# A change to a kernel

A Trainium2 kernel in raw Bass. Each change is traced through the code before it is run; then its result is given, and at the end why.

## The inputs

The reference program's inputs, by name, type and shape:

~~~text
L0_attn_a_x: float32 [1, 4096, 256]
L0_attn_a_Wq: float32 [256, 256]
L0_attn_a_Wk: float32 [256, 256]
L0_attn_a_Wv: float32 [256, 256]
L0_attn_a_Wo: float32 [256, 256]
L0_attn_a_bo: float32 [256]
L0_attn_a_denom_bias: float32 [1, 16, 1, 1]
L0_attn_b_q_proj_weight: float32 [256, 256]
L0_attn_b_k_proj_weight: float32 [256, 256]
L0_attn_b_v_proj_weight: float32 [256, 256]
L0_attn_b_o_proj_weight: float32 [256, 256]
L0_ffn_phi_w: float32 [2048, 256]
L0_ffn_phi_b: float32 [2048]
L0_ffn_expert_w: float32 [64, 256, 256]
L0_ffn_expert_b: float32 [64, 256]
~~~

## The kernel

This version passes the check below. Parts that the changes do not touch are left out, as marked.

~~~python
from contextlib import ExitStack, contextmanager
import concourse.bass as bass
from concourse import mybir
F32 = mybir.dt.float32
BF16 = mybir.dt.bfloat16
F16 = mybir.dt.float16
U32 = mybir.dt.uint32
ALU = mybir.AluOpType
ACT = mybir.ActivationFunctionType
AX = mybir.AxisListType
P = 128
N, D = 4096, 256
T = N // P
DC = D // P
HEADS, HD = 16, 16
SCALE = float(HD) ** -0.5
EPS = 1e-5
NEG = -3.0e38
BANK = 512
ROWS = 3 * HD
ROWS_M = ROWS + 3
# ... lines 22 to 24 left out
VW = HD + 1
G = N // BANK
KB = BANK // P
SLOTS, NE, PS = 2048, 64, 32
# ... lines 29 to 36 left out
def phase_of(nc, tag):
    sems = []
    def sem(name):
        sems.append(nc.alloc_semaphore(f"{tag}_{name}"))
        return sems[-1]
    with ExitStack() as ctx:
        yield ctx, sem, lambda name, shape, dt=F32: ctx.enter_context(nc.sbuf_tensor(f"{tag}_{name}", shape, dt))
    nc.clear_and_free_semaphores(sems)
    nc.all_engine_barrier(sem_only=True)
def wait(eng, sem, value):
    if isinstance(value, int) and value <= 0:
        return
    eng.wait_ge(sem, value)
class Scales:
# ... lines 51 to 54 left out
    def make(self, dve, flat, gathered_at, chain, gathered):
        dve.tensor_reduce(self.top[:, :], flat, AX.X, ALU.max).then_inc(chain, 1)
        dve.tensor_reduce(self.bottom[:, :], flat, AX.X, ALU.min).then_inc(chain, 1)
# ... lines 58 to 62 left out
        dve.tensor_reduce(self.top[:, :], gathered_at, AX.X, ALU.max).then_inc(chain, 1)
# ... lines 64 to 66 left out
        dve.tensor_scalar(self.power[:, :].bitcast(U32), self.largest[:, :].bitcast(U32), 0x7F800000, None,
                          ALU.bitwise_and).then_inc(chain, 1)
        dve.wait_ge(chain, 7)
        dve.reciprocal(self.inverse[:, :], self.power[:, :]).then_inc(chain, 1)
        dve.wait_ge(chain, 8)
        return 8
    def gather(self, pe, m, at, chain, gathered):
        pe.wait_ge(chain, 4)
        pe.matmul(at, self.spread[:, :], m.ident[:, :], start=True, stop=True).then_inc(gathered, 1)
    def cut(self, dve, flat, parts, done):
        dve.tensor_scalar(parts[:, 0, :], flat, self.scale[:, 0:1], None, ALU.mult).then_inc(done, 1)
        dve.wait_ge(done, 1)
        dve.scalar_tensor_tensor(parts[:, 1, :], flat, self.scale[:, 0:1], parts[:, 0, :],
                                 ALU.mult, ALU.subtract).then_inc(done, 1)
def load_and_cut(nc, m, ps, x_in, phi_in, pb_in, phi_parts, pb_parts, qk_weights):
    with phase_of(nc, "cut") as (ctx, sem, sb):
        phi, parts = sb("phi", [P, DC, SLOTS]), sb("parts", [P, 2, DC, SLOTS], F16)
        row, rest = sb("row", [1, SLOTS]), sb("rest", [1, SLOTS])
        bparts = sb("bparts", [1, 3, SLOTS], BF16)
# ... lines 86 to 91 stand in the diff
        row_cut = sem("row_cut")
        stored = sem("stored")
        wqk, wtop, wspread = sb("wqk", [P, 4, DC * D]), sb("wtop", [P, 4]), sb("wspread", [P, 4, P])
        wpower = sb("wpower", [P, 4])
        w_loaded, w_chain, w_gathered = sem("w_loaded"), sem("w_chain"), sem("w_gathered")
        block = ctx.enter_context(nc.Block())
        phi_f, parts_f = phi[:, :, :].rearrange("p c e -> p (c e)"), parts[:, :, :, :].rearrange("p i c e -> p i (c e)")
        @block.sync
        def _(sp):
            sp.dma_start(phi[:, :, :], phi_in.rearrange("(c p) e -> p c e", p=P)).then_inc(loaded, 16)
            sp.dma_start(row[:, :], pb_in.rearrange("(a s) -> a s", a=1)).then_inc(row_loaded, 16)
            for i, wi in enumerate(qk_weights):
                sp.dma_start(wqk[:, i, :].rearrange("p (c o) -> p c o", c=DC),
                             wi.rearrange("(c p) o -> p c o", p=P)).then_inc(w_loaded, 16)
            sp.dma_start(m.x[:, :, :], x_in.rearrange("a (t p) d -> p (a t) d", p=P)).then_inc(x_loaded, 16)
            for part in range(2):
                sp.wait_ge(phi_cut, part + 1)
# ... lines 109 to 114 stand in the diff
        def _(pool):
            pool.wait_ge(cleared, 1)
# ... lines 117 to 124 stand in the diff
                                         (m.sameneg[:, :].rearrange("p (a c) -> p a c", a=4), [[0, 4], [-1, 32]], -1.0)):
                    pool.wait_ge(built, n)
                    pool.affine_select(out=t, in_=t, pattern=pattern, compare_op=ALU.not_equal,
                                       fill=fill, base=-32 * j, channel_multiplier=1).then_inc(built, 1)
                    n += 1
            pool.wait_ge(built, n)
        @block.tensor
        def _(pe):
            pe.wait_ge(built, 1)
            scales.gather(pe, m, ps[:, 0:P], chain, gathered)
            pe.wait_ge(w_chain, 2)
            for i in range(4):
                mm = pe.matmul(ps[:, BANK + i * P:BANK + (i + 1) * P], wspread[:, i, :], m.ident[:, :], start=True, stop=True)
            mm.then_inc(w_gathered, 1)
        @block.vector
        def _(dve):
            for t in (m.ident, m.identb, m.identh, m.mask_qk, m.same, m.sameneg):
                dve.memset(t[:, :], 0.0)
            dve.memset(m.onesb[:, :], 1.0).then_inc(cleared, 1)
# ... lines 144 to 151 left out
            dve.tensor_reduce(wtop[:, :], wqk[:, :, :], AX.X, ALU.max, apply_absolute_value=True).then_inc(w_chain, 1)
# ... lines 153 to 166 left out
            dve.tensor_reduce(wtop[:, :], ps[:, BANK:2 * BANK].rearrange("p (i n) -> p i n", i=4), AX.X, ALU.max).then_inc(w_chain, 1)
# ... lines 168 to 180 left out
def transposed(nc, ps, tag, src, dst, after=None):
    jobs = [(tg, c) for tg in range(T // 4) for c in range(DC)]
    def pe_part(pe, ident, ready, filled, act_copied, dve_copied, cut=False):
        for i, (tg, c) in enumerate(jobs):
            ready(pe, 4 * tg + 4)
            if i >= 4:
                if cut:
                    pe.wait_ge(dve_copied, i - 3)
                else:
                    wait(pe, act_copied if i % 2 == 0 else dve_copied, (i - 4) // 2 + 1)
            for k in range(4):
                mm = pe.transpose(ps[:, (i % 4) * BANK + k * P:(i % 4) * BANK + (k + 1) * P],
                                  src[:, 4 * tg + k, c * P:(c + 1) * P], ident)
            mm.then_inc(filled, 1)
# ... lines 195 to 200 left out
def layernorm(nc, m, ps, tag, xln, xlnT, by_token=None, loads=()):
    cut = by_token is not None
    GT = 4
    with phase_of(nc, tag) as (ctx, sem, sb):
        stats, mv = sb("stats", [P, T, 6]), sb("mv", [P, T, 2])
        ve, sd, rs = sb("ve", [P, T]), sb("sd", [P, T]), sb("rs", [P, T])
# ... lines 207 to 212 left out
        jobs = [(tg, c) for tg in range(T // 4) for c in range(DC)]
# ... lines 214 to 226 left out
        def _(dve):
            def statistics(g):
# ... lines 229 to 234 left out
                dve.tensor_scalar(group(ve, g), mv[:, GT * g:GT * (g + 1), 1], EPS, None, ALU.add).then_inc(ve_done, 1)
# ... lines 236 to 257 left out
            GROUPS = T // GT
# ... lines 259 to 267 left out
        def _(act):
# ... lines 269 to 272 left out
            for g in range(T // GT):
                if g + 1 < T // GT:
# ... lines 275 to 285 left out
        def _(pool):
            if cut:
                for g in range(T // GT):
# ... lines 289 to 294 left out
def project_qkv(nc, m, ps, tag, xlnT, v, layer, wq, wk, wv, parts_q, parts_k):
    HALF = N // 2
    NB = HALF // BANK
    with phase_of(nc, tag) as (ctx, sem, sb):
        w = [sb(f"w{i}", [P, DC, D]) for i in range(3)]
        cut = sb("cut", [P, 2, 2, HALF], F16)
# ... lines 301 to 321 left out
        def _(pe):
            n = 0
            for j, (i, oc, hf) in enumerate(jobs):
                if oc == 0 and hf == 0:
                    pe.wait_ge(w_loaded[i], 16)
                for b in range(NB):
                    wait(pe, low, n - 3)
                    for c in range(DC):
                        mm = pe.matmul(ps[:, (n % 4) * BANK:(n % 4 + 1) * BANK], w[i][:, c, oc * P:(oc + 1) * P],
                                       xlnT[:, c, hf * HALF + b * BANK:hf * HALF + (b + 1) * BANK],
                                       start=(c == 0), stop=(c == DC - 1))
                    mm.then_inc(made, 1)
                    n += 1
            pe.wait_ge(w_loaded[2], 16)
            for t in range(T):
                wait(pe, v_kept, t - 3)
                for c in range(DC):
                    mm = pe.matmul(ps[:, (4 + t % 4) * BANK:(4 + t % 4) * BANK + D], xlnT[:, c, t * P:(t + 1) * P],
                                   w[2][:, c, :], start=(c == 0), stop=(c == DC - 1))
                mm.then_inc(v_made, 1)
        @block.scalar
        def _(act):
            n = 0
            for j, (i, oc, hf) in enumerate(jobs):
                scale = m.qk_scale[:, 2 * layer + i:2 * layer + i + 1]
                wait(act, stored[j % 2], 32 * (j // 2))
# ... lines 348 to 352 left out
            for t in range(T):
# ... lines 354 to 357 left out
        def _(pool):
            pool.memset(v[:, :, :, HD:VW], 1.0)
        @block.vector
        def _(dve):
            n = 0
            for j, (i, oc, hf) in enumerate(jobs):
                scale = m.qk_scale[:, 2 * layer + i:2 * layer + i + 1]
                for b in range(NB):
                    dve.wait_ge(high, n + 1)
                    dve.scalar_tensor_tensor(cut[:, j % 2, 1, b * BANK:(b + 1) * BANK], ps[:, (n % 4) * BANK:(n % 4 + 1) * BANK],
                                             scale, cut[:, j % 2, 0, b * BANK:(b + 1) * BANK],
                                             ALU.mult, ALU.subtract).then_inc(low, 1)
                    n += 1
QUADS = HEADS // 4
UNITS = [(quad, g) for quad in range(QUADS) for g in (range(G) if quad % 2 == 0 else range(G - 1, -1, -1))]
def key_blocks(g):
    whole, last = list(range(KB * g)), [KB * g + d for d in range(KB)]
    if g == 0:
        return last
    return [kb for j in range(KB) for kb in (*whole[j * g:j * g + 1], last[KB - 1 - j], *whole[j * g + 1:(j + 1) * g])]
# ... lines 378 to 386 stand in the diff
    u, kb = STEPS[s]
    return BANK - P * max(0, kb - KB * UNITS[u][1])
def is_diagonal(s):
    u, kb = STEPS[s]
    return kb >= KB * UNITS[u][1]
def score_items(u):
    g = UNITS[u][1]
    return [("S", u, 2 * pair + h, t, c, min(BANK, P * (KB * g + t + 1) - BANK * c))
            for t in range(KB) for c in range(g + 1) for pair in range(2) for h in (1, 0)]
def lead_line():
    ends = [4 * KB * sum(UNITS[w][1] + 1 for w in range(u + 1)) for u in range(NU)]
    first = [4 * FIRST_STEP[u] for u in range(NU)]
    points = [(0, ends[1])] + [(first[u] - PLACE_LAG, ends[u]) for u in range(2, NU)]
    line, at = [ends[1]], 0
    while points[at][0] < points[-1][0]:
        x, y = points[at]
        best = max(range(at + 1, len(points)), key=lambda i: (points[i][1] - y) / (points[i][0] - x))
        x1, y1 = points[best]
        line += [-(-(y1 - y) * (n - x) // (x1 - x)) + y for n in range(x + 1, x1 + 1)]
        at = best
    return line + [ends[-1]] * (4 * NS + 1 - len(line))
def ring_schedule():
    scores = [what for u in range(NU) for what in score_items(u)]
    line = lead_line()
    after = [[] for _ in range(4 * NS + 1)]
    made, cuts, turn = 0, [], 0
    def put(tile, upto, moved):
        nonlocal made
        while made < upto:
            after[tile].append(scores[made])
            u = scores[made][1]
            made += 1
            moved += 1
            if made == len(scores) or scores[made][1] != u:
                cuts.append((u, tile, moved))
        return moved
    moved = put(0, len(score_items(0)) + MAXIMA_LAG, 0)
    after[0].append(("M", cuts.pop(0)[0]))
    put(0, line[0], moved)
    for tile in range(0, 4 * NS, 2):
# ... lines 427 to 442 stand in the diff
MAXIMA_AFTER = [ITEM_STEP[RING_ITEMS[LAST_SCORE[u]]] for u in range(NU)]
PLACED = 8
def attention(nc, m, ps, tag, layer, v, attn, parts_q, parts_k, denom_bias):
    with phase_of(nc, tag) as (ctx, sem, sb):
        q = [[sb(f"q{i}{j}", [P, N], F16) for j in range(2)] for i in range(2)]
# ... lines 448 to 454 stand in the diff
        m3 = [sb(f"m3_{i}", [P, 4, 3, KB], F16) for i in range(2)]
        mt = [sb(f"mt_{i}", [4 * 3 * KB, P], F16) for i in range(4)]
        minus = sb("minus", [3, N], F16)
        den, rden = sb("den", [P, KB, 4]), sb("rden", [P, KB, 4])
        dbias = sb("dbias", [P, HEADS])
        ST, RING = 0, ST_RING * BANK
        OUT = ps[:, 7 * BANK:8 * BANK]
        set_up = sem("set_up")
        db_loaded, db_ready = sem("db_loaded"), sem("db_ready")
        p_loaded = [sem("p_loaded0"), sem("p_loaded1")]
        minus_placed = sem("minus_placed")
        ring_ready, ring_read = sem("ring_ready"), sem("ring_read")
        m_full = sem("m_full")
        m_chain = sem("m_chain")
        m_cut = sem("m_cut")
        m_placed = [sem(f"m_placed{i}") for i in range(PLACED)]
        st_ready, pt_ready = sem("st_ready"), sem("pt_ready")
        masked = sem("masked")
        pv_done = sem("pv_done")
        o_copied = sem("o_copied")
        d_chain = sem("d_chain")
# ... lines 476 to 482 stand in the diff
                loaded = p_loaded[quad % 2]
                for h in range(4):
                    r, rows = 64 * (h % 2), slice((4 * quad + h) * HD, (4 * quad + h + 1) * HD)
                    qt, kt = q[quad % 2][h // 2], k[quad % 2][h // 2]
                    sp.dma_start(qt[r:r + HD, :], parts_q[0, rows, :]).then_inc(loaded, 16)
                    sp.dma_start(kt[r:r + 2 * HD, :], parts_k[:, rows, :]).then_inc(loaded, 16)
                    sp.dma_start(qt[r + HD:r + 3 * HD, :], parts_q[:, rows, :]).then_inc(loaded, 16)
                    sp.dma_start(kt[r + 2 * HD:r + 3 * HD, :], parts_k[0, rows, :]).then_inc(loaded, 16)
            def place(u):
                quad, g = UNITS[u]
                sp.wait_ge(ring_read, ITEM_AT["M", u] + 1)
                for h in range(4):
                    r = 64 * (h % 2) + ROWS
                    sp.dma_start(q[quad % 2][h // 2][r:r + 3, g * BANK:(g + 1) * BANK],
                                 mt[u % 4][3 * KB * h:3 * KB * (h + 1), :]
                                 ).then_inc(m_placed[u % PLACED], 16)
            if denom_bias is not None:
                sp.dma_start(dbias[:, :], denom_bias.rearrange("a h b c -> (a b c) h").partition_broadcast(P)
# ... lines 501 to 503 left out
            for i in range(2):
                for j in range(2):
                    for r in (ROWS, 64 + ROWS):
# ... lines 507 to 509 left out
            for quad in range(2, QUADS):
                over = FIRST_STEP[G * (quad - 1)]
                while placed < NU and ITEM_STEP["M", placed] < over:
                    place(placed)
                    placed += 1
                sp.wait_ge(st_ready, 4 * over)
                load(quad)
            for u in range(placed, NU):
                place(u)
            for i, s in enumerate(m_placed):
                sp.wait_ge(s, 64 * (NU // PLACED))
        @block.gpsimd
        def _(pool):
            pool.memset(minus[:, :], -1.0 / M_SCALE).then_inc(set_up, 1)
            def cut_maxima(u):
                pool.wait_ge(m_full, u + 1)
                if u >= 2:
                    pool.wait_ge(ring_ready, ITEM_AT["M", u - 2] + 1)
                parts = m3[u % 2]
                pool.tensor_scalar(mscaled[:, :, :], mfull[u % 2][:, :, :], M_SCALE, None, ALU.mult).then_inc(m_chain, 1)
                pool.wait_ge(m_chain, 4 * u + 1)
                pool.tensor_copy(parts[:, :, 0, :], mscaled[:, :, :]).then_inc(m_chain, 1)
                pool.wait_ge(m_chain, 4 * u + 2)
                pool.tensor_tensor(mrest[:, :, :], mscaled[:, :, :], parts[:, :, 0, :], ALU.subtract).then_inc(m_chain, 1)
                pool.wait_ge(m_chain, 4 * u + 3)
                pool.tensor_copy(parts[:, :, 1, :], mrest[:, :, :]).then_inc(m_chain, 1)
                pool.wait_ge(m_chain, 4 * u + 4)
                pool.tensor_tensor(parts[:, :, 2, :], mrest[:, :, :], parts[:, :, 1, :], ALU.subtract).then_inc(m_cut, 1)
                pool.wait_ge(m_cut, u + 1)
            cut = 0
            for s in range(-1, NS):
                if s >= 0 and is_diagonal(s):
                    pool.wait_ge(pt_ready, 4 * s + 4)
                    block_p = pt[:, s % PT_RING, :, 0:P]
                    pool.affine_select(out=block_p, in_=block_p, pattern=[[0, 4], [1, P]], compare_op=ALU.is_ge,
                                       fill=0.0, base=0, channel_multiplier=-1).then_inc(masked, 1)
                while cut < NU and MAXIMA_AFTER[cut] <= s:
                    cut_maxima(cut)
# ... lines 548 to 559 stand in the diff
                    for t in range(KB):
# ... lines 561 to 580 stand in the diff
                n, h, width = 4 * s + i, i, step_width(s)
                r, at = 64 * (h % 2), ST + (n % ST_RING) * BANK
                if kb == 0 and i == 0:
                    pe.wait_ge(m_placed[u % PLACED], 64 * (u // PLACED + 1))
                wait(pe, pt_ready, n - ST_RING + 1)
# ... lines 586 to 605 stand in the diff
            pe.wait_ge(db_ready, 1)
            for s in range(NS):
                for i in range(4):
                    scores_t(s, i)
                    if s == NS - 1 and i == 3:
# ... lines 611 to 619 stand in the diff
        def _(act):
            unscale = act.alloc_register(f"{tag}_unscale")
            act.reg_load(unscale, m.qk_unscale[0:1, layer:layer + 1].bitcast(U32))
            def copy_out(u):
                act.wait_ge(pv_done, FIRST_STEP[u + 1])
                if u >= 2:
                    act.wait_ge(ring_ready, ITEM_AT["T", u - 2] + 1)
                act.activation(osb[:, u % 2, :], OUT, ACT.Copy).then_inc(o_copied, 1)
            if denom_bias is not None:
# ... lines 629 to 638 stand in the diff
                    act.activation(pt[:, s % PT_RING, i, 0:width], ps[:, at:at + width], ACT.Exp,
                                   scale=unscale).then_inc(pt_ready, 1)
            copy_out(NU - 1)
        @block.vector
        def _(dve):
            dve.memset(OUT, 0.0).then_inc(db_ready, 1)
            if denom_bias is not None:
                dve.wait_ge(db_ready, 2)
            def divide(u, at):
                quad, g = UNITS[u]
                turned = ps[:, at:at + BANK].rearrange("p (t h c) -> p t h c", t=KB, h=4)
                ops = 1 if denom_bias is None else 2
                source = turned[:, :, :, HD]
                if u:
                    dve.wait_ge(ring_read, ITEM_AT["T", u - 1] + 1)
                if denom_bias is not None:
                    dve.tensor_tensor(den[:, :, :], source, dbias[:, 4 * quad:4 * quad + 4].unsqueeze(1).broadcast_to([P, KB, 4]),
                                      ALU.add).then_inc(d_chain, 1)
                    dve.wait_ge(d_chain, ops * u + 1)
                    source = den[:, :, :]
                dve.reciprocal(rden[:, :, :], source).then_inc(d_chain, 1)
                dve.wait_ge(d_chain, ops * (u + 1))
                dve.tensor_tensor(attn[:, KB * g:KB * (g + 1), 4 * HD * quad:4 * HD * (quad + 1)].rearrange("p t (h d) -> p t h d", h=4),
                                  turned[:, :, :, 0:HD], rden[:, :, :].unsqueeze(3).broadcast_to([P, KB, 4, HD]),
                                  ALU.mult).then_inc(ring_read, 1)
            for n, what in enumerate(RING_ITEMS):
                at = slot_of(n)
                dve.wait_ge(ring_ready, n + 1)
                if what[0] == "T":
                    divide(what[1], at)
                    continue
                if what[0] == "M":
                    u = what[1]
                    if u >= 4:
                        dve.wait_ge(m_placed[(u - 4) % PLACED], 64 * ((u - 4) // PLACED + 1))
                    dve.tensor_copy(mt[u % 4][:, :], ps[0:4 * 3 * KB, at:at + P // 2].bitcast(F16)).then_inc(ring_read, 1)
# ... lines 675 to 686 stand in the diff
                    dve.tensor_reduce(mfull[u % 2][:, :, :], mx[u % 2][:, :, :, 0:g + 1], AX.X, ALU.max).then_inc(m_full, 1)
def project_out(nc, m, ps, tag, attn, wo, bias):
    with phase_of(nc, tag) as (ctx, sem, sb):
        attnT = sb("attnT", [P, DC, N])
        w = sb("w", [P, DC, D])
        brow = sb("brow", [P, D])
        w_loaded, b_loaded = sem("w_loaded"), sem("b_loaded")
        filled, act_copied, dve_copied = sem("filled"), sem("act_copied"), sem("dve_copied")
        biased, made, added = sem("biased"), sem("made"), sem("added")
        pe_part, copy_part = transposed(nc, ps, tag, attn, attnT)
        block = ctx.enter_context(nc.Block())
        @block.sync
        def _(sp):
            sp.dma_start(w[:, :, :], wo.rearrange("(c p) o -> p c o", p=P)).then_inc(w_loaded, 16)
            if bias is not None:
                sp.dma_start(brow[:, :], bias.partition_broadcast(P)).then_inc(b_loaded, 16)
        @block.tensor
        def _(pe):
            pe_part(pe, m.ident[:, :], lambda eng, n: None, filled, act_copied, dve_copied)
            pe.wait_ge(w_loaded, 16)
            pe.wait_ge(act_copied, T // 4)
            pe.wait_ge(dve_copied, T // 4)
            for t in range(T):
                wait(pe, added, t - 3)
                for c in range(DC):
                    mm = pe.matmul(ps[:, (4 + t % 4) * BANK:(4 + t % 4) * BANK + D], attnT[:, c, t * P:(t + 1) * P],
                                   w[:, c, :], start=(c == 0), stop=(c == DC - 1))
                mm.then_inc(made, 1)
# ... lines 715 to 718 left out
        def _(pool):
            if bias is not None:
                pool.wait_ge(b_loaded, 16)
                for t in range(T):
                    pool.tensor_tensor(m.x[:, t, :], m.x[:, t, :], brow[:, :], ALU.add).then_inc(biased, 1)
        @block.vector
        def _(dve):
            copy_part(dve, dve.tensor_copy, 1, filled, dve_copied)
            for t in range(T):
# ... lines 728 to 730 left out
                dve.tensor_tensor(m.x[:, t, :], ps[:, (4 + t % 4) * BANK:(4 + t % 4) * BANK + D], m.x[:, t, :],
                                  ALU.add).then_inc(added, 1)
def dispatch(nc, m, ps, tag, xtok, xlnT, phi, pb3, xacc, mct):
    SUPERS = T // 2
    UNIT = SLOTS // 2
    UN = UNIT // PS
    with phase_of(nc, tag) as (ctx, sem, sb):
        shifted = sb("shifted", [P, 2, UNIT])
        ex = sb("ex", [P, 4, UNIT])
        disp = [sb(f"disp{i}", [P, 4, 2, UNIT], F16) for i in range(2)]
# ... lines 741 to 746 left out
        m3 = sb("m3", [P, 3, PS], BF16)
        LOGITS, XACC, TURN = 0, 4, 6
# ... lines 749 to 781 left out
        def _(act):
            def run(s, parity, u):
                n = 4 * s + u
                if logits_in(s):
                    act.wait_ge(sub_done, n + 1)
                    wait(act, d_ready, n - 3)
                    act.activation(ex[:, u, :], shifted[:, u % 2, :], ACT.Exp, scale=m.unscale[:, 0:1]).then_inc(e_done, 1)
                if u < 4 and (logits_in(s) or u == 0) and not (isinstance(n, int) and n == 0):
                    v, p = (u - 1) % 4, parity if u else 1 - parity
                    base = 5 * (2 * s + u // 2)
                    if u % 2 == 1:
                        wait(act, c_turned, 2 * s + u // 2)
                        act.wait_ge(c_chain, base + 1)
                        act.copy(m3[:, 0, :], mc[:, :]).then_inc(c_chain, 1)
                    act.wait_ge(sum_done, 2 * n)
                    wait(act, d_made, n - 2)
                    act.activation(rds[:, v % 2, :], rd[:, v % 2, :], ACT.Copy, scale=D_SCALE).then_inc(r_scaled, 1)
                    if u % 2 == 1:
                        act.wait_ge(c_chain, base + 3)
                        act.copy(m3[:, 1, :], mrest[:, :]).then_inc(c_chain, 1)
                    wait(act, xa_ready, 8 * (s if u else s - 1) - (12 if v % 2 == 0 else 8))
# ... lines 803 to 806 left out
        def _(pe):
            def run(s, parity, u):
                n = 4 * s + u
                if logits_in(s):
                    wait(pe, sub_done, n - 1)
                    for b in range(UNIT // BANK):
# ... lines 813 to 817 left out
                        mm = pe.matmul(out, m.onesb[0:3, :], pb3[0:3, e0:e0 + BANK], start=False, stop=True)
                    mm.then_inc(l_ready, 1)
                if products_in(s, u):
# ... lines 821 to 823 left out
                    for pair in range(2):
                        k = 8 * s - 10 + 2 * u + pair
                        wait(pe, xa_read, k - 1)
                        for e in range(2):
                            eb = 4 * quarter + 2 * pair + e
                            out = ps[:, (XACC + pair) * BANK + e * D:(XACC + pair) * BANK + (e + 1) * D]
                            for tile in range(2):
                                for i, (dp, xp) in enumerate(((0, 0), (0, 1), (1, 0))):
                                    mm = pe.matmul(out, disp[p][:, 2 * tile + eb // 8, dp, (eb % 8) * P:(eb % 8 + 1) * P],
                                                   xtok[:, bass.ds(2 * (s - behind) + tile, 1), xp, :].rearrange("p a d -> p (a d)"),
                                                   start=(tile == 0 and i == 0), stop=(tile == 1 and i == 2))
                        mm.then_inc(xa_ready, 1)
                if turns(s, u):
                    tile = 2 * s + u // 2 - 1
                    pe.wait_ge(c_chain, 5 * tile + 5)
                    wait(pe, c_kept, tile)
                    pe.transpose(ps[0:3 * PS, TURN * BANK:TURN * BANK + P // 2].bitcast(BF16),
                                 m3[:, :, :].rearrange("p a s -> p (a s)"), m.identb[:, :]).then_inc(c_turned, 1)
# ... lines 842 to 856 left out
        def _(dve):
            dve.memset(xacc[:, :, :], 0.0).then_inc(cleared, 1)
            dve.wait_ge(cleared, 1)
            def sums(n, u):
                dve.wait_ge(e_done, n + 1)
                dve.tensor_reduce(sd[:, u % 2, :], ex[:, u, :].rearrange("p (n q) -> p n q", q=PS),
                                  AX.X, ALU.add).then_inc(sum_done, 1)
                dve.wait_ge(sum_done, 2 * n + 1)
                wait(dve, r_scaled, n - 1)
# ... lines 866 to 870 left out
            def run(s, parity, u):
                n = 4 * s + u
                if logits_in(s):
                    at = (LOGITS + 2 * (u % 2)) * BANK
                    l3 = ps[:, at:at + UNIT].rearrange("p (n q) -> p n q", q=PS)
                    dve.wait_ge(l_ready, n + 1)
                    dve.tensor_reduce(md[:, u % 2, :], l3, AX.X, ALU.max).then_inc(md_done, 1)
                    dve.tensor_reduce(mcp[:, u % 2, :], ps[:, at:at + UNIT].rearrange("p (n q) -> p q n", q=PS),
                                      AX.X, ALU.max).then_inc(md_done, 1)
                    dve.wait_ge(md_done, 2 * n + 1)
                    wait(dve, e_done, n - 1)
# ... lines 882 to 889 left out
                base = 5 * (2 * s + u // 2)
                if logits_in(s) and u % 2 == 1:
                    dve.wait_ge(c_chain, base + 2)
                    dve.tensor_tensor(mrest[:, :], mc[:, :], m3[:, 0, :], ALU.subtract).then_inc(c_chain, 1)
                if products_in(s, u):
                    quarter = (u - 1) % 4
                    for pair in range(2):
# ... lines 897 to 899 left out
                        dve.scalar_tensor_tensor(xacc[:, eb:eb + 2, :],
                                                 ps[:, (XACC + pair) * BANK:(XACC + pair + 1) * BANK].rearrange("p (e d) -> p e d", e=2),
                                                 1.0 / (D_SCALE * XLN_SCALE), xacc[:, eb:eb + 2, :],
                                                 ALU.mult, ALU.add).then_inc(xa_read, 1)
                if logits_in(s) and u % 2 == 1:
                    dve.wait_ge(c_chain, base + 4)
                    dve.tensor_tensor(m3[:, 2, :], mrest[:, :], m3[:, 1, :], ALU.subtract).then_inc(c_chain, 1)
# ... lines 907 to 909 left out
def experts(nc, m, ps, tag, xacc, yt, ew, eb_in):
    RING = 4
    with phase_of(nc, tag) as (ctx, sem, sb):
        w = sb("w", [P, RING, 4, DC, D])
# ... lines 914 to 917 left out
        w_loaded = [sem(f"w_loaded{i}") for i in range(RING)]
# ... lines 919 to 925 left out
        def _(sp):
            for b in range(EB):
# ... lines 928 to 931 left out
                wait(sp, y_ready, b - RING + 1)
                for j in range(4):
                    sp.dma_start(w[:, b % RING, j, :, :], ew[4 * b + j].rearrange("(c p) h -> p c h", p=P)).then_inc(w_loaded[b % RING], 16)
        @block.vector
        def _(dve):
# ... lines 937 to 944 left out
            dve.tensor_scalar(ve[:, :], mv[:, :, 1], EPS, None, ALU.add).then_inc(ve_done, 1)
# ... lines 946 to 956 left out
            for b in range(EB):
                dve.wait_ge(y_ready, b + 1)
                dve.tensor_tensor(yt[:, b, :], ps[:, (4 + b % 4) * BANK:(4 + b % 4) * BANK + D], bias[:, b, :],
                                  ALU.add).then_inc(y_kept, 1)
# ... lines 961 to 968 left out
        def _(pe):
            for i in range(EB // 4 * DC):
                bg, c = divmod(i, DC)
                pe.wait_ge(tanh_done, bg + 1)
                wait(pe, copied, i - 3)
                for k in range(4):
                    mm = pe.transpose(ps[:, (i % 4) * BANK + k * P:(i % 4) * BANK + (k + 1) * P],
                                      xacc[:, 4 * bg + k, c * P:(c + 1) * P], m.ident[:, :])
                mm.then_inc(filled, 1)
            pe.wait_ge(copied, EB // 4 * DC)
            for b in range(EB):
                pe.wait_ge(w_loaded[b % RING], 64 * (b // RING + 1))
                wait(pe, y_kept, b - 3)
                for c in range(DC):
                    for j in range(4):
                        n0 = (4 * b + j) * PS
                        mm = pe.matmul(ps[32 * j:32 * j + 32, (4 + b % 4) * BANK:(4 + b % 4) * BANK + D],
                                       xT[:, c, n0:n0 + PS], w[:, b % RING, j, c, :], start=(c == 0), stop=(c == DC - 1))
                mm.then_inc(y_ready, 1)
def combine(nc, m, ps, tag, xlnT, phi, pbcol, mct, yt, out):
# ... lines 989 to 995 left out
    with phase_of(nc, tag) as (ctx, sem, sb):
        ct = [sb(f"ct{i}", [P, EB, BANK]) for i in range(2)]
        ctp = [t[:, :, :].bitcast(F16) for t in ct]
# ... lines 999 to 1001 left out
        yp = sb("yp", [P, 2, EB, D], F16)
        LT, Y = 0, 4
# ... lines 1004 to 1020 left out
        def groups(eng, run):
            run(0, 0, True, False)
            with eng.Fori(0, G // 2 - 1) as it:
                run(2 * it + 1, 1, True, True)
                run(2 * it + 2, 0, True, True)
            run(G - 1, 1, True, True)
            run(G, 0, False, True)
        @block.tensor
        def _(pe):
            def run(g, parity, logits, products):
                def logits_t(b):
                    n = EB * g + b
                    wait(pe, ct_exp, n - 3)
# ... lines 1034 to 1040 left out
                def product(i):
# ... lines 1042 to 1044 left out
                    for kb in range(4 * quarter, 4 * quarter + 4):
                        for k, (cp, y) in enumerate(((0, 0), (0, 1), (1, 0))):
                            mm = pe.matmul(ps[:, (Y + zt) * BANK:(Y + zt) * BANK + D],
                                           ctp[1 - parity][:, kb, cp * BANK + zt * P:cp * BANK + (zt + 1) * P], yp[:, y, kb, :],
                                           start=(kb == 0 and k == 0), stop=(kb == EB - 1 and k == 2))
                    if i == EB - 1:
                        mm.then_inc(y_ready, 1)
# ... lines 1052 to 1073 left out
        def _(act):
            def run(g, parity, logits, products):
                if logits:
                    wait(act, y_ready, g)
                for what, b in TURNS:
                    if what == "exp" and logits:
# ... lines 1080 to 1082 left out
                    if what == "high" and products:
# ... lines 1084 to 1087 left out
        def _(pool):
            pool.sem_inc(y_ready, 1)
            pool.sem_inc(x_added, 1)
            def run(g, parity, logits, products):
                if not logits:
                    return
                wait(pool, sum_ready, g)
                for b in range(1, EB):
                    n = (EB - 1) * g + b - 1
                    pool.wait_ge(ct_exp, EB * g + b + 1)
                    wait(pool, added, n)
                    pool.tensor_tensor(csum[:, :], ct[parity][:, 0, :] if b == 1 else csum[:, :],
                                       ct[parity][:, b, :], ALU.add).then_inc(added, 1)
            groups(pool, run)
        @block.vector
        def _(dve):
# ... lines 1104 to 1110 left out
            def run(g, parity, logits, products):
# ... lines 1112 to 1132 left out
                for half in range(2):
                    xt = m.x[:, bass.ds(4 * (g - 1) + 2 * half, 2), :]
                    banks = ps[:, (Y + 2 * half) * BANK:(Y + 2 * half + 2) * BANK].rearrange("p (a n) -> p a n", a=2)
                    last = dve.scalar_tensor_tensor(xt, banks[:, :, 0:D],
                                                    scales.back[:, 0:1], xt, ALU.mult, ALU.add)
                last.then_inc(x_added, 1)
            groups(dve, run)
        @block.sync
        def _(sp):
            if out is None:
                return
            o = out.rearrange("a (t p) d -> p (a t) d", p=P)
            def run(g, parity, logits, products):
                if products:
                    sp.wait_ge(x_added, g + 1)
                    sp.dma_start(o[:, bass.ds(4 * (g - 1), 4), :], m.x[:, bass.ds(4 * (g - 1), 4), :]).then_inc(stored, 16)
            groups(sp, run)
            sp.wait_ge(stored, 16 * G)
def build(nc, t, out):
    with ExitStack() as ctx:
        sb = lambda n, shape, dt=F32: ctx.enter_context(nc.sbuf_tensor(n, shape, dt))
        ps_t = ctx.enter_context(nc.psum_tensor("ps", [P, 8 * BANK], F32))
        ps = ps_t[:, :]
        m = Kept()
# ... lines 1157 to 1163 stand in the diff
        m.unscale = sb("unscale", [P, 1])
        phi_parts = nc.dram_tensor("phi_parts", (2, P, DC, SLOTS), F16).ap()
        pb_parts = nc.dram_tensor("pb_parts", (1, 3, SLOTS), BF16).ap()
        load_and_cut(nc, m, ps, t["x"], t["phi_wT"], t["phi_b"], phi_parts, pb_parts,
                     (t["a_WqT"], t["a_WkT"], t["b_WqT"], t["b_WkT"]))
        def attention_layer(tag, layer, wq, wk, wv, wo, bias, denom_bias):
            parts_q = nc.dram_tensor(f"{tag}_parts_q", (2, D, N), F16).ap()
            parts_k = nc.dram_tensor(f"{tag}_parts_k", (2, D, N), F16).ap()
            with nc.sbuf_tensor(f"{tag}_attn", [P, T, D], F32) as attn:
                with nc.sbuf_tensor(f"{tag}_v", [P, T, HEADS, VW], F32) as v:
                    with nc.sbuf_tensor(f"{tag}_xlnT", [P, DC, N], F32) as xlnT:
                        layernorm(nc, m, ps, f"{tag}_ln", attn, xlnT)
                        project_qkv(nc, m, ps, f"{tag}_qkv", xlnT, v, layer, wq, wk, wv, parts_q, parts_k)
                    attention(nc, m, ps, f"{tag}_att", layer, v, attn, parts_q, parts_k, denom_bias)
                project_out(nc, m, ps, f"{tag}_out", attn, wo, bias)
        def mixture_layer(tag, last):
            with ExitStack() as c2:
                sb2 = lambda n, shape, dt=F32: c2.enter_context(nc.sbuf_tensor(f"{tag}_{n}", shape, dt))
                xlnT, xacc = sb2("xlnT", [P, 2, DC, N], F16), sb2("xacc", [P, EB, D])
                phi, pb3 = sb2("phi", [P, 2, DC, SLOTS], F16), sb2("pb3", [3, SLOTS], BF16)
# ... lines 1184 to 1186 left out
                with nc.sbuf_tensor(f"{tag}_xtok", [P, T, 2, D], F16) as xtok:
                    with nc.sbuf_tensor(f"{tag}_xln", [P, T, D], F32) as xln:
# ... lines 1189 to 1191 left out
                combine(nc, m, ps, f"{tag}_comb", xlnT, phi, pbcol, mct, xacc, out if last else None)
# ... lines 1193 to 1196 left out
def kernel(**inputs):
# ... lines 1198 to 1202 left out
    for short, name in (("q", "Wq"), ("k", "Wk"), ("v", "Wv"), ("o", "Wo")):
        arrays[f"a_W{short}T"] = _np.asarray(inputs[f"L0_attn_a_{name}"]).T
        arrays[f"b_W{short}T"] = _np.asarray(inputs[f"L0_attn_b_{short}_proj_weight"]).T
    arrays["a_bo"] = inputs["L0_attn_a_bo"]
    arrays["a_db"] = inputs["L0_attn_a_denom_bias"]
    arrays["phi_wT"] = _np.asarray(inputs["L0_ffn_phi_w"]).T
    arrays["phi_b"] = inputs["L0_ffn_phi_b"]
    arrays["phi_bT"] = _np.asarray(inputs["L0_ffn_phi_b"]).reshape(EB, P).T
# ... lines 1211 to 1214 left out
    for name, a in arrays.items():
# ... lines 1216 to 1222 left out
~~~

## The check

Each version is built for the chip and then run in the instruction-level simulator with its race detector on. The run must end, and the outputs must be finite and agree with the reference within bounds. A version can fail by a data race, a semaphore race, a deadlock, NaN or inf, wrong values, a read of memory that it has not written, or a refusal by the build. The simulator fills memory that was never written with NaN and refuses most reads of bytes that still belong to an earlier tile.

## Change 1, to the kernel above

~~~diff
--- before.py
+++ after.py
@@ -86,6 +86,7 @@
         scales, bscale = Scales(sb, "phi"), sb("bscale", [P, 1])
         loaded, row_loaded, x_loaded = sem("loaded"), sem("row_loaded"), sem("x_loaded")
         cleared, built = sem("cleared"), sem("built")
+        turned_halves = sem("turned_halves")
         chain = sem("chain")
         gathered = sem("gathered")
         phi_cut = sem("phi_cut")
@@ -109,6 +110,11 @@
                 sp.dma_start(phi_parts[part], parts[:, part, :, :]).then_inc(stored, 16)
             sp.wait_ge(row_cut, 6)
             sp.dma_start(pb_parts, bparts[:, :, :]).then_inc(stored, 16)
+            sp.wait_ge(built, 1)
+            for turned, straight in ((m.mask_turned, m.mask_qk), (m.identb_turned, m.identb)):
+                for r in (0, P // 2):
+                    sp.dma_start(turned[r:r + P // 2, :], straight[P // 2 - r:P - r, :]).then_inc(turned_halves, 16)
+            sp.wait_ge(turned_halves, 64)
             sp.wait_ge(stored, 48)
             sp.wait_ge(x_loaded, 16)
         @block.gpsimd
@@ -117,8 +123,8 @@
             for t in (m.ident, m.identb, m.identh):
                 pool.affine_select(out=t[:, :], in_=t[:, :], pattern=[[-1, P]], compare_op=ALU.not_equal,
                                    fill=1.0, base=0, channel_multiplier=1)
-            pool.affine_select(out=m.mask_qk[:, :], in_=m.mask_qk[:, :], pattern=[[-1, BANK]],
-                               compare_op=ALU.is_ge, fill=NEG, base=BANK - P, channel_multiplier=1).then_inc(built, 1)
+            pool.affine_select(out=m.mask_qk[:, :], in_=m.mask_qk[:, :], pattern=[[-1, P]],
+                               compare_op=ALU.is_ge, fill=NEG, base=0, channel_multiplier=1).then_inc(built, 1)
             n = 1
             for j in range(4):
                 for t, pattern, fill in ((m.same[:, :].rearrange("p (a c) -> p a c", a=4), [[0, 4], [-1, 32]], 1.0),
@@ -378,9 +384,9 @@
 STEPS = [(u, kb) for u, (quad, g) in enumerate(UNITS) for kb in key_blocks(g)]
 NU, NS = len(UNITS), len(STEPS)
 FIRST_STEP = [STEPS.index((u, 0)) for u in range(NU)] + [NS]
-PT_RING = 2
+PT_RING = 3
 ST_RING = 3
-S_RING = 4
+PAIRS = 2
 MAXIMA_LAG, PLACE_LAG = 8, 16
 DIAG_BEFORE = [sum(kb >= KB * UNITS[u][1] for u, kb in STEPS[:s]) for s in range(NS + 1)]
 def step_width(s):
@@ -427,16 +433,15 @@
         upto = min(made + 2 * (-(-(line[min(tile + 2, 4 * NS)] - made) // 2)), len(scores))
         put(tile + 1, min(made + 1, upto), 0)
         put(tile + 2, upto, 0)
-        for n in (tile + 1, tile + 2):
-            if cuts and n >= cuts[0][1] + MAXIMA_LAG:
-                after[n].append(("M", cuts.pop(0)[0]))
-            if turn < NU and n >= min(4 * (FIRST_STEP[turn + 1] + 2) + 4, 4 * NS):
-                after[n].append(("T", turn))
-                turn += 1
+        if cuts and tile + 2 >= cuts[0][1] + MAXIMA_LAG:
+            after[tile + 2].append(("M", cuts.pop(0)[0]))
+        if turn < NU and tile + 2 >= min(4 * (FIRST_STEP[turn + 1] + 2) + 4, 4 * NS):
+            after[tile + 2].append(("T", turn))
+            turn += 1
     after[4 * NS] += [("T", u) for u in range(turn, NU)]
     return after
 ITEMS_AFTER = ring_schedule()
-RING_ITEMS = [what for items in ITEMS_AFTER for what in items]
+RING_ITEMS = [what for items in ITEMS_AFTER for what in items if what[0] != "S" or what[2] % 2 == 0]
 ITEM_AT = {what: n for n, what in enumerate(RING_ITEMS)}
 ITEM_STEP = {what: (tile - 1) // 4 for tile, items in enumerate(ITEMS_AFTER) for what in items}
 LAST_SCORE = [max(n for n, what in enumerate(RING_ITEMS) if what[0] == "S" and what[1] == u) for u in range(NU)]
@@ -448,7 +453,6 @@
         k = [[sb(f"k{i}{j}", [P, N], F16) for j in range(2)] for i in range(2)]
         pt = sb("pt", [P, PT_RING, 4, BANK])
         osb = sb("osb", [P, 2, BANK])
-        dump = sb("dump", [P, S_RING, BANK], BF16)
         mx = [sb(f"mx{i}", [P, 4, KB, G]) for i in range(2)]
         mfull = [sb(f"mfull{i}", [P, 4, KB]) for i in range(2)]
         mscaled, mrest = sb("mscaled", [P, 4, KB]), sb("mrest", [P, 4, KB])
@@ -476,7 +480,7 @@
         block = ctx.enter_context(nc.Block())
         LOADS = 16 * 4 * 4
         def slot_of(n):
-            return RING + (n % S_RING) * BANK
+            return RING + (n % PAIRS) * 2 * BANK
         @block.sync
         def _(sp):
             def load(quad):
@@ -548,12 +552,31 @@
                     cut += 1
         @block.tensor
         def _(pe):
-            count = [0]
+            def score(what):
+                _, u, h, t, c, width = what
+                quad, g = UNITS[u]
+                n = ITEM_AT["S", u, h - h % 2, t, c, width]
+                if h % 2 == 1:
+                    wait(pe, ring_read, n - PAIRS + 1)
+                    if t == 0 and c == 0 and h == 1 and u % G == 0:
+                        wait(pe, p_loaded[quad % 2], LOADS * ((quad + 1) // 2))
+                r, t0, at = 64 * (h % 2), (KB * g + t) * P, slot_of(n) + (h % 2) * BANK
+                masked_end = c == g
+                mm = pe.matmul(ps[:, at:at + width], q[quad % 2][h // 2][r:r + ROWS, t0:t0 + P],
+                               k[quad % 2][h // 2][r:r + ROWS, c * BANK:c * BANK + width], start=True, stop=not masked_end)
+                if masked_end:
+                    last = ps[:, at + width - P:at + width]
+                    pe.matmul(last, m.identb[r:r + P // 2, :], m.mask_qk[r:r + P // 2, :], start=False, stop=False)
+                    mm = pe.matmul(last, m.identb_turned[r:r + P // 2, :], m.mask_turned[r:r + P // 2, :], start=False, stop=True)
+                if h % 2 == 0:
+                    mm.then_inc(ring_ready, 1)
             def item(what):
-                n = count[0]
-                count[0] += 1
+                if what[0] == "S":
+                    score(what)
+                    return
+                n = ITEM_AT[what]
                 at = slot_of(n)
-                wait(pe, ring_read, n - S_RING + 1)
+                wait(pe, ring_read, n - PAIRS + 1)
                 if what[0] == "T":
                     u = what[1]
                     pe.wait_ge(o_copied, u + 1)
@@ -561,20 +584,10 @@
                         mm = pe.transpose(ps[:, at + t * P:at + (t + 1) * P], osb[:, u % 2, t * P:(t + 1) * P], m.ident[:, :])
                     mm.then_inc(ring_ready, 1)
                     return
-                if what[0] == "M":
-                    u = what[1]
-                    pe.wait_ge(m_cut, u + 1)
-                    pe.transpose(ps[0:4 * 3 * KB, at:at + P // 2].bitcast(F16), m3[u % 2][:, :, :, :].rearrange("p h a t -> p (h a t)"),
-                                 m.identh[:, :]).then_inc(ring_ready, 1)
-                    return
-                _, u, h, t, c, width = what
-                quad, g = UNITS[u]
-                if t == 0 and c == 0 and h == 1 and u % G == 0:
-                    pe.wait_ge(p_loaded[quad % 2], LOADS * (quad // 2 + 1))
-                r, t0 = 64 * (h % 2), (KB * g + t) * P
-                qt, kt = q[quad % 2][h // 2], k[quad % 2][h // 2]
-                pe.matmul(ps[:, at:at + width], qt[r:r + ROWS, t0:t0 + P], kt[r:r + ROWS, c * BANK:c * BANK + width],
-                          start=True, stop=True).then_inc(ring_ready, 1)
+                u = what[1]
+                pe.wait_ge(m_cut, u + 1)
+                pe.transpose(ps[0:4 * 3 * KB, at:at + P // 2].bitcast(F16), m3[u % 2][:, :, :, :].rearrange("p h a t -> p (h a t)"),
+                             m.identh[:, :]).then_inc(ring_ready, 1)
             def scores_t(s, i):
                 u, kb = STEPS[s]
                 quad, g = UNITS[u]
@@ -586,20 +599,25 @@
                 pe.matmul(ps[:, at:at + width], k[quad % 2][h // 2][r:r + ROWS_M, kb * P:(kb + 1) * P],
                           q[quad % 2][h // 2][r:r + ROWS_M, (g + 1) * BANK - width:(g + 1) * BANK],
                           start=True, stop=True).then_inc(st_ready, 1)
-            def p_v(s):
+            def p_v(s, half):
                 u, kb = STEPS[s]
                 quad, g = UNITS[u]
-                width = step_width(s)
-                if is_diagonal(s):
-                    pe.wait_ge(masked, DIAG_BEFORE[s + 1])
-                else:
-                    pe.wait_ge(pt_ready, 4 * s + 4)
-                if kb == 0:
-                    wait(pe, o_copied, u)
-                for h in range(4):
-                    mm = pe.matmul(OUT[32 * h:32 * h + VW, BANK - width:BANK], v[:, kb, 4 * quad + h, :],
-                                   pt[:, s % PT_RING, h, 0:width], start=(kb == 0), stop=(s + 1 == FIRST_STEP[u + 1]))
-                mm.then_inc(pv_done, 1)
+                left = BANK - step_width(s)
+                lo, hi = max(left, half * BANK // 2), (half + 1) * BANK // 2
+                first, last = s == FIRST_STEP[u], s + 1 == FIRST_STEP[u + 1]
+                if lo < hi:
+                    if is_diagonal(s):
+                        pe.wait_ge(masked, DIAG_BEFORE[s + 1])
+                    else:
+                        pe.wait_ge(pt_ready, 4 * s + 4)
+                    if first and half == 0:
+                        wait(pe, o_copied, u)
+                    for h in range(4):
+                        mm = pe.matmul(OUT[32 * h:32 * h + VW, lo:hi], v[:, kb, 4 * quad + h, :],
+                                       pt[:, s % PT_RING, h, lo - left:hi - left],
+                                       start=(first and half == 0), stop=(last and half == 1))
+                    if half == 1:
+                        mm.then_inc(pv_done, 1)
             for what in ITEMS_AFTER[0]:
                 item(what)
             pe.wait_ge(minus_placed, 16 * 8)
@@ -611,9 +629,13 @@
                         break
                     for what in ITEMS_AFTER[4 * s + i + 1]:
                         item(what)
+                    if i == 1 and s >= 2:
+                        p_v(s - 2, 1)
                 if s:
-                    p_v(s - 1)
-            p_v(NS - 1)
+                    p_v(s - 1, 0)
+            p_v(NS - 2, 1)
+            p_v(NS - 1, 0)
+            p_v(NS - 1, 1)
             for what in ITEMS_AFTER[4 * NS]:
                 item(what)
         @block.scalar
@@ -629,10 +651,10 @@
                 act.wait_ge(db_loaded, 16)
                 act.activation(dbias[:, :], dbias[:, :], ACT.Exp).then_inc(db_ready, 1)
             for s in range(NS):
-                if s - 1 in FIRST_STEP[1:]:
-                    copy_out(FIRST_STEP.index(s - 1) - 1)
                 wait(act, pv_done, s - PT_RING + 1)
                 for i in range(4):
+                    if i == 2 and s - 1 in FIRST_STEP[1:]:
+                        copy_out(FIRST_STEP.index(s - 1) - 1)
                     n, width = 4 * s + i, step_width(s)
                     at = ST + (n % ST_RING) * BANK
                     act.wait_ge(st_ready, n + 1)
@@ -675,12 +697,8 @@
                     continue
                 _, u, h, t, c, width = what
                 g = UNITS[u][1]
-                place = mx[u % 2][:, h, t, c:c + 1]
-                if c * BANK + width == P * (KB * g + t + 1):
-                    dve.tensor_tensor_reduce(dump[:, n % S_RING, 0:width], ps[:, at:at + width], m.mask_qk[:, BANK - width:BANK], 1.0, NEG,
-                                             ALU.add, ALU.max, place).then_inc(ring_read, 1)
-                else:
-                    dve.tensor_reduce(place, ps[:, at:at + width], AX.X, ALU.max).then_inc(ring_read, 1)
+                both = ps[:, at:at + 2 * BANK].rearrange("p (a n) -> p a n", a=2)[:, :, 0:width]
+                dve.tensor_reduce(mx[u % 2][:, h:h + 2, t, c], both, AX.X, ALU.max).then_inc(ring_read, 1)
                 if n == LAST_SCORE[u]:
                     dve.wait_ge(ring_read, n + 1)
                     wait(dve, m_cut, u - 1)
@@ -1157,7 +1175,8 @@
         m.x = sb("x", [P, T, D])
         m.ident, m.identb = sb("ident", [P, P]), sb("identb", [P, P], BF16)
         m.identh = sb("identh", [P, P], F16)
-        m.mask_qk = sb("mask_qk", [P, BANK])
+        m.mask_qk, m.mask_turned = sb("mask_qk", [P, P], BF16), sb("mask_turned", [P, P], BF16)
+        m.identb_turned = sb("identb_turned", [P, P], BF16)
         m.same, m.sameneg = sb("same", [P, P]), sb("sameneg", [P, P], BF16)
         m.qk_scale, m.qk_unscale = sb("qk_scale", [P, 4]), sb("qk_unscale", [P, 2])
         m.onesb = sb("onesb", [P, P], BF16)
~~~

### Trace

1. Hunks in order.
   - load_and_cut: adds semaphore `turned_halves`, and four SBUF-to-SBUF DMAs into `m.mask_turned` and `m.identb_turned`. `mask_qk` shrinks to one [P, P] triangle.
   - Constants: `PT_RING` goes from 2 to 3. `S_RING` goes, and `PAIRS = 2` comes in.
   - ring_schedule: M and T are placed only at `tile + 2`. `RING_ITEMS` counts only even-head scores.
   - attention: `dump` goes; `slot_of` steps two banks.
   - PE: `score` replaces the old score code, masks by matmul, signals once per pair and holds a new `p_loaded` wait. `p_v` is split into halves.
   - ACT: `copy_out` moves to `i == 2`.
   - DVE: one reduce over two banks.
   - build: `mask_qk` becomes bf16, and two [P, P] bf16 tensors are added.

2. Turned halves. At r=0 rows 0..63 receive straight rows 64..127; at r=64 rows 64..127 receive rows 0..63. Four DMAs at 16 give 64, matching `sp.wait_ge(turned_halves, 64)`. Could a source be unbuilt? `built` first rises on the `mask_qk` select, which follows the `identb` select on Pool. Each core works through its own share in order, so completion of the later one on all cores covers the earlier. `sp.wait_ge(built, 1)` closes the question, and the phase-end barrier orders the later PE reads.

3. Mask arithmetic. With K=64, `m.identb[r:r+64]` against `m.mask_qk[r:r+64]` adds the mask to output rows r..r+63, and the turned pair adds it to the other 64. Both operands sit on the same row half as the score matmul. -3.0e38 is finite in bf16, and products with 0 stay 0. `p - n >= 0` keeps the lower triangle, which is what a causal query row needs. The group is start, then two accumulations in one bank: the score's start clears the bits and then sets those it writes, so the mask adds.

4. Banks. ST takes banks 0..2 and RING starts at 3. `slot_of` gives 3 or 5, and the odd head adds one bank, so 3..6; OUT is 7. The two row tiles of a pair (h=1 at rows 64, h=0 at rows 0) write different banks, as the Trainium skill's PSUM page requires of different row tiles that access PSUM at the same time.

5. Pair numbering. `score_items` yields heads 1, 0, 3, 2. `upto` adds an even amount; the opening `put` adds `len + 8`, and unit counts are multiples of 16. So `made` is even at each even tile, and M and T land between pairs. The odd head waits ring_read >= n-1: pair n=0 and n=1 do not wait, and n=2 waits for 1, meaning item 0 was read. The even head needs no wait of its own. Its `ring_ready` increment also covers the odd head, since matmuls complete in program order.

6. The wait for loads. Old line: `pe.wait_ge(p_loaded[quad % 2], LOADS * (quad // 2 + 1))`. New line: `wait(pe, p_loaded[quad % 2], LOADS * ((quad + 1) // 2))`. `load(quad)` issues 4 heads times 4 DMAs, each +16, so 256 = LOADS per quad, on semaphore quad % 2. Required values:
   - quad 0: 256. New (0+1)//2 = 0, so 0.
   - quad 1: 256. New 256.
   - quad 2: 512 on p_loaded[0]. New 3//2 = 1, so 256.
   - quad 3: 512. New 512.

   For quad 0 the helper `wait` has `if isinstance(value, int) and value <= 0: return`, so no wait is emitted.

7. Does another wait cover quad 0? The PE body begins `for what in ITEMS_AFTER[0]: item(what)`. The first item is ("S", 0, 1, 0, 0, 128), with n = 0. `wait(pe, ring_read, -1)` emits nothing, then the load wait emits nothing, then the matmul reads `q[0][0][64:112, 0:128]` and `k[0][0][64:112, 0:128]`. `minus_placed` and `db_ready` are waited only after this loop. The DMAs of `load(0)` into those rows are issued in the same phase by SP and signal only `p_loaded[0]`. The call itself is in lines left out, but these rows are written in this phase by `load` alone. Nothing orders the PE reads after the DMA writes.

8. Does quad 2 repeat it? `load(2)` is issued after `st_ready` reaches 4 * over, overwriting quad 0's tensors. The PE asks only for 256, already reached by quad 0's load, so its first quad-2 score can read while the DMA is still writing. This is a second fault of the same kind.

9. What does the early read see? By sizes, q lies over the freed `xlnT` (32768 bytes) and k begins over `w` and `cut`, all written before. Stale bytes rather than fresh NaN are likely, so an unordered read and write on q and k comes before any unwritten-memory finding. Stale fp32 bits read as fp16 might be NaN or inf further on, but that is downstream.

10. `p_v` halves. First step of a unit: half 0 starts and clears the bank's bits on that quadrant; half 1 has start=False, finds bits clear and overwrites. `pv_done` rises once per step, in half 1. At s the ACT waits pv_done >= s-2, so step s-3 has left its slot; 3 slots fit.

11. `copy_out` at s = F+1, i = 2 needs pv_done = F. PE issues `p_v(F-1, 1)` after i = 1 of step F+1, needing only earlier exponentials and, when step F-1 is diagonal, its `masked` count. `p_v(F, 0)`, at the end of that step, waits `o_copied`, which ACT supplies before its third exponential. PE's `scores_t(F+1, 3)` needs pt_ready of (F+1, 0), given before the copy. No cycle shows.

12. Space in attention, in bytes.
    - x, attn, q and k are 32768 each (131072), v is 34816, pt 24576, osb 4096, minus 8192, mt 1024 and mx 1024: 204800.
    - m3, mfull, mscaled, mrest, den, rden and dbias are about 640.
    - Kept: ident 512, identb 256, identh 256, mask_qk 256, mask_turned 256, identb_turned 256, same 512, sameneg 256, onesb 256, scalars 28, so 2844.

    The total is about 208284 against 212992, so it fits.

13. DVE reduce: the input is [P, 2, width] over two banks from a single PSUM source and the output `mx[:, h:h+2, t, c]` is [P, 2] in SBUF. Both are legal.

14. Weighing: the masking, banks, ring counts and halves hold. The load wait is short by one whole quad for quads 0 and 2. The quad 0 case is met at the first matmul of the first attention phase on every schedule, since no wait exists. The forecast is an unordered PE read of q and k against the loading DMAs, a data race.

Verdict before the run: it fails with a data race (chance of passing: 3 in 100).

### Result

The version read memory that it had not written, or went out of bounds.

~~~text
RuntimeError: Attempt to read data for sbuf tensor a_att_q00 (id: 49) accessed memory that's potentially conflicting with
  - a_xlnT (line 1193, 
~~~

## Trying a fix

Steps 6 to 8 found this fault. The message names `a_att_q00`, the `q[0][0]` of the first score matmul, whose bytes still count as `a_xlnT` because no wait on `p_loaded[0]` precedes the read. The printed text is cut after that tensor. The count must be `LOADS * (quad // 2 + 1)` again, for quads 0 and 2 alike.

~~~diff
--- before.py
+++ after.py
@@ -560,5 +560,5 @@
                     wait(pe, ring_read, n - PAIRS + 1)
                     if t == 0 and c == 0 and h == 1 and u % G == 0:
-                        wait(pe, p_loaded[quad % 2], LOADS * ((quad + 1) // 2))
+                        pe.wait_ge(p_loaded[quad % 2], LOADS * (quad // 2 + 1))
                 r, t0, at = 64 * (h % 2), (KB * g + t) * P, slot_of(n) + (h % 2) * BANK
                 masked_end = c == g
~~~

The waits become 256, 256, 512 and 512, the full sums of `load(quad)`. The head-1 score is the first of its unit, so queue order covers the other heads and the transposed scores. The wait could only stall if `load(2)` needed a step behind it; its own gate, `st_ready` at `4 * over`, existed before with the same scores running ahead. What remains is a second fault in masks, halves or ring counts, which the trace found sound. Chance of passing: 88 in 100.

The patched version passed the check.

The pass confirms that the first scores find `q` and `k` loaded. The line cures the fault: it counts all 256 increments per load, asks 512 for quad 2, and gives up no part of the change. The calls that issue the loads of quads 0 and 1 are in lines left out, so the totals for them rest on one call of `load` each. The quad 2 wait was not tested alone, and the patched version was not run on a chip. One wait ahead of the `ITEMS_AFTER[0]` loop would serve quad 0, but quad 2 would still need its own.

## Why change 1 failed

The deciding rule comes from the check: most reads of bytes that still belong to an earlier tile are refused, and this matmul's was. `xlnT` closes before `attention` opens, so the freed bytes that the first score reads become the new tensor's own only through the loads. Before the change, `pe.wait_ge(p_loaded[quad % 2], LOADS * (quad // 2 + 1))` held the PE until they had landed.

A chip could be harmed: the Trainium skill's DMA page gives only the full completion count as proof of landed data, so the PE could multiply leftover fp32 bits read as fp16.

The trace in hindsight. Steps 6 and 7 reached the cause; only the class was wrong. Step 9 says "Stale bytes rather than fresh NaN are likely, so an unordered read and write on q and k comes before any unwritten-memory finding." That assumed leftover bytes count as written. Step 9 itself placed q over the freed `xlnT`, and the check names a refusal for just that read. Here it came at the first read, while those bytes still belonged to `a_xlnT`. Step 14 repeated the error.

Step 8's second fault, quad 2 asking 256 where 512 is needed, never showed in a run, as the simulator stopped earlier. It would concern bytes that the quad 0 loads had already written, so there a race is the likely class. The patched version lacks it.

To carry over. When a wait's target formula is rewritten, evaluate it for every index, zero included, against the total that the semaphore reaches once that index's own loads have landed. If the lost wait guarded the first read of a buffer placed on freed space, and that read comes while the bytes still belong to an earlier tile, expect this simulator's refusal of them before a race report.
